# A change to a kernel

A Trainium2 kernel in raw Bass. Each change is traced through the code before it is run; then its result is given, and at the end why.

## The inputs

From the reference program:

~~~python
kernel_name = 'mk_cond_resid_d4_seqx_r4_10edf6'
~~~

The reference program's inputs, by name, type and shape:

~~~text
x: float32 [32, 64, 512]
itok_Bx257_0_4111: int32 [32, 257]
itok_B_37_3939: int32 [32]
itok_B_0_7: int32 [32]
itok_B_0_3: int32 [32]
itok_B_0_6: int32 [32]
L0_cond_Wq: float32 [512, 512]
L0_cond_Wk: float32 [256, 512]
L0_cond_Wv: float32 [256, 512]
L0_cond_Wo: float32 [512, 512]
L0_cond_q_norm_scale: float32 [64]
L0_cond_k_norm_scale: float32 [64]
L0_cond_k_blocks: float32 [4112, 4, 16, 64]
L0_cond_v_blocks: float32 [4112, 4, 16, 64]
L1_cond_weights: float32 [8, 64, 64]
L2_cond_W_base: float32 [512, 512]
L2_cond_Wt: float32 [512, 512]
L2_cond_A: float32 [4, 16, 512]
L2_cond_B_w: float32 [4, 512, 16]
L2_cond_Wp: float32 [512, 512]
L2_cond_scaling: float32 [4]
L3_cond_W: float32 [512, 512]
L3_cond_A: float32 [8, 16, 512]
L3_cond_Bm: float32 [8, 512, 16]
L3_cond_scalings: float32 [8]
~~~

## The kernel

This version passes the check below. Parts that the changes do not touch are left out, as marked.

~~~python
import concourse.bass as bass
from concourse import mybir
from contextlib import ExitStack
import numpy as np
NB, NT, D = 32, 64, 512
G, HD = 4, 64
BLOCK, WINDOW, NSLOT = 16, 256, 257
NPOOL = 16 * NSLOT
TILES = NB // 2
C = D // 128
WS = 21
NW = 5
WX = WS + NW
WK = WS * BLOCK
CH = 3
KP = WK // CH
SP_ = KP // BLOCK
NE2, NE3, RANK = 4, 8, 16
STAGES = 3
WINDOWS = 5
NONE = 1 << 20
NEG = 1.0e30
SHIFT = 271
WIN_COLS = 32 * WS
TABLE_ROWS = NB * NSLOT + WS - WS + 4
_WIDTHS = [[("ident", 128), ("same_batch", 128), ("of3", NE3)],
           [("order", NW * NW * NB), ("off", 1), ("toff", NW * BLOCK), ("code", 1), ("ones", NB)],
           [("inv", 32), ("tpos", 1), ("win", 1)]]
CONST, NCONST = {}, [0, 0, 0]
# ... lines 30 to 35 left out
    def put(name, a):
        k, c, w = CONST[name]
        t[k][:a.shape[0], c:c + w] = a.reshape(a.shape[0], w)
# ... lines 39 to 57 left out
def after(eng, sem, value):
    if value > 0:
        eng.wait_ge(sem, value)
def build(nc, xt, xtok, kvrows, wkv, wq, wo, qs, ks, w1, wbn, wt, a2t, b2t, wpt, s2, w3, a3t, b3t, s3,
          table, kvl, subj, ad2, ad3, const, constf, conste, masks, out):
    f32, i32, f16, f32r = mybir.dt.float32, mybir.dt.int32, mybir.dt.float16, mybir.dt.float32r
    ALU, ACT, AX = mybir.AluOpType, mybir.ActivationFunctionType, mybir.AxisListType.X
    ctx = ExitStack()
    with ctx:
        def sb(name, shape, dt=f32):
            return ctx.enter_context(nc.sbuf_tensor(name, shape, dt))
        def sem(name):
            return ctx.enter_context(nc.semaphore(name))
        newkv = nc.dram_tensor("newkv", [NB * NT + 1, 2 * G * HD], f32).ap()
        newkv_t = newkv[1:NB * NT + 1, :].rearrange("(n p) f -> n p f", p=128)
        utab2 = nc.dram_tensor("utab2", [NE3 * NE2, RANK, 512], f32).ap()
        utab3 = nc.dram_tensor("utab3", [NE3, RANK, 512], f32).ap()
        ttab2 = nc.dram_tensor("ttab2", [NE2, 128, C, 2 * RANK], f32).ap()
        ttab3 = nc.dram_tensor("ttab3", [NE3, 128, C, 2 * RANK], f32).ap()
        wtab = nc.dram_tensor("wtab", [8, NT, NT], f32).ap()
        cst = [sb("cst", [128, NCONST[0]]), sb("cst_few", [NB, NCONST[1]]), sb("cst_first", [128, NCONST[2]])]
        def con(name, rows=128):
            k, c, w = CONST[name]
            return cst[k][0:rows, c:c + w]
        ident = con("ident")
        wq_s = [sb(f"wq_{w}", [128, C, 512], f32r) for w in ("hi", "lo")]
        wo_s = [sb(f"wo_{w}", [128, C, 512], f32r) for w in ("hi", "lo")]
        wf_s = [sb(f"wf_{w}", [128, C, 512], f32r) for w in ("hi", "lo")]
# ... lines 86 to 91 left out
        def part(rows, words, dt=f32):
            v = windows[0:rows, at[0]:at[0] + words]
            at[0] += words
            return v if dt == f32 else v.bitcast(dt)
# ... lines 96 to 136 left out
        w1i = [sb(f"w1i{i}", [128, 128]) for i in range(2)]
# ... lines 138 to 154 left out
        def early(name, shape, dt=f32):
            return early_ctx.enter_context(nc.sbuf_tensor(name, shape, dt))
# ... lines 157 to 170 left out
        mask = [sb(f"mask{i}", [128, WK]) for i in range(3)]
        ot_s = [sb(f"ot_{w}", [128, 4, 128], f32r) for w in ("hi", "lo")]
        x1 = wbn_late[:, 0:512]
        xtok_s = stage[0]
        x2_s = [sb(f"x2_{w}", [128, C, 128], f32r) for w in ("hi", "lo")]
        xo = [w3_late[:, 1024 + 512 * i:1536 + 512 * i] for i in range(2)]
        zm = w3_late[:, 0:128]
        tsel = [sb(f"tsel{i}", [128, C, 4, 2 * RANK], f32r) for i in range(2)]
        usel = [stage[1][:], wbn_late[:, 512:1024]]
        banks = ctx.enter_context(nc.psum_tensor("banks", [128, 8, 512], f32))
        bank = [banks[:, i] for i in range(8)]
        sbk = bank[0:4]
        tb = bank[4:6]
        ob = bank[6]
        gb = bank[7]
        names = """l_first l_const l_few l_kvc l_kv l_ad l_scale l_table l_wbn l_w3 l_low l_wt l_wpt l_low3 l_w1tab
            set_dve zeroed row0_stored slot_ready blk_ready blkd_ready blkrow_mm blkrow_ev covered same_ready later_ready
            lose_mm wcode_ready win_mm rows_ready idx_ready tab_ready scale_ready sin_done qtab_ready meta_ready w1_ident
            ka_mm k_sq k_vc k_ss k_ms k_rstd k_t2 k_n k_rot
            wb_ident w3_ident split_hi split_lo up_mm up_ev t2_mm t2_hi t2_ev t3_mm t3_hi t3_ev ct_mm ct_ev u2f_mm u2f_ev
            b3_scaled comb_mm comb_ev wf_mm wf_hi wf_ev u_stored
            l_xtok xq_hi xq_lo q_mm q_sq q_ss q_ms q_rstd q_t2 q_n q_rot qt_mm qt_ev
            kt_mm kt_ev s_mm negs_ready exp_done rinv_ready norm_done pt_mm pt_ev pv_mm ot_hi ot_lo
            wo_mm x1_ready l1_mm x2_hi x2_lo z_mm z_ready out_mm xo_ready""".split()
        S = {n: sem(n) for n in names}
        l_wkv = [sem(f"l_wkv{i}") for i in range(C)]
        l_stage = [sem(f"l_stage{i}") for i in range(STAGES)]
        l_xt = [sem(f"l_xt{i}") for i in range(4)]
        l_mask = [sem(f"l_mask{i}") for i in range(3)]
        l_w1 = [sem(f"l_w1{i}") for i in range(2)]
        l_sel = [sem(f"l_sel{i}") for i in range(2)]
        kv_stored = [sem(f"kv_stored{i}") for i in range(2)]
        stored = [sem(f"stored{i}") for i in range(2)]
        kv_in = [sem(f"kv_in{i}") for i in range(WINDOWS)]
        block = ctx.enter_context(nc.Block())
        splits = [(w[0][:, c], w[1][:, c], src[:, c]) for w, src in ((wq_s, wq), (wo_s, wo)) for c in range(C)]
        PAIRS = TILES // 2
        HW = WX * NB // 2
        HR = WIN_COLS // 2
        def x_count(t):
            return 1 if t == 0 else 4 + t // 4 + (1 if t % 4 else 0)
        def table_half(eng, w, a):
            lo, hi = (nscale[w][:, 32 * h:32 * h + 32].unsqueeze(1).to_broadcast([128, TILES, 32]) for h in (0, 1))
            if a == 0:
                eng.tensor_tensor(costab[w][:, :, 0:32], cosx[:], lo, ALU.mult)
                return eng.tensor_tensor(costab[w][:, :, 32:64], cosx[:], hi, ALU.mult)
            eng.tensor_tensor(sintab[w][:, :, 32:64], sinx[:], lo, ALU.mult)
            return eng.tensor_tensor(sintab[w][:, :, 0:32], nsinx[:], hi, ALU.mult)
        def qb(t):
            return gb if t == 0 else sbk[3]
        def kpair(i):
            return banks[:, 2 * (i % 3):2 * (i % 3) + 2]
        @block.sync
        def _(sp):
            sp.dma_start(wkv_s[:, 0], wkv[:, 0]).then_inc(l_wkv[0], 16)
            sp.dma_start(xt_s[0][:], xt[0]).then_inc(l_xt[0], 16)
            for c in range(1, C):
                sp.dma_start(wkv_s[:, c], wkv[:, c]).then_inc(l_wkv[c], 16)
            for i in range(1, 4):
                sp.dma_start(xt_s[i][:], xt[i]).then_inc(l_xt[i], 16)
            for w, src in (("q", qs), ("k", ks)):
                sp.dma_start(nscale[w][:], src.partition_broadcast(128)).then_inc(S["l_scale"], 16)
            def load_split(k):
                after(sp, S["split_lo"], k - STAGES + 1)
                sp.dma_start(stage[k % STAGES][:], splits[k][2]).then_inc(l_stage[k % STAGES], 16)
            def load_keys_x(i):
                for n in (2 * i + 4, 2 * i + 5):
                    sp.wait_ge(S["ka_mm"], n - 3)
                    if n == 4:
                        sp.wait_ge(S["xq_lo"], 1)
                    sp.dma_start(xt_s[n % 4][:], xt[n]).then_inc(l_xt[n % 4], 16)
            def store_pair(i):
                sp.wait_ge(S["k_rot"], i + 1)
                sp.wait_ge(S["k_vc"], i + 1)
                for a in range(2):
                    sp.dma_start(newkv_t[2 * i + a], kvo[i % 2][:, a]).then_inc(kv_stored[i % 2], 16)
            def load_rows(dst, src, name):
                for c in range(C):
                    sp.dma_start(dst[:, c], src[:, c]).then_inc(S[name], 16)
            def spread_rows():
                sp.wait_ge(S["rows_ready"], 1)
                for s in range(SP_):
                    sp.dma_start(idx_all[BLOCK * s:BLOCK * s + BLOCK].rearrange("p (k c) b -> p k c b", k=2),
                                 rows.rearrange("p k (c s b) -> p k c s b", c=CH, s=SP_)[:, :, :, s, :]).then_inc(S["idx_ready"], 16)
# ... lines 255 to 283 left out
            def load_x(t):
                if t < 4:
                    sp.wait_ge(S["ka_mm"], TILES)
                else:
                    sp.wait_ge(S["xq_lo"], t - 3)
                sp.dma_start(xt_s[t % 4][:], xt[t]).then_inc(l_xt[t % 4], 16)
            def load_mask(b):
                after(sp, S["negs_ready"], 4 * (b - 2))
                o = sp.value_load(offi[0:1, b:b + 1], min_val=0, max_val=SHIFT)
                sp.dma_start(mask[b % 3][:], masks[:, bass.ds(o, WK)]).then_inc(l_mask[b % 3], 16)
            def load_tile(t):
                i = t % 2
                after(sp, S["l1_mm"], t - 1)
                for u in range(2):
                    s = sp.value_load(subj_s[0:1, 2 * t + u:2 * t + u + 1], min_val=0, max_val=7)
                    h = slice(64 * u, 64 * u + 64)
                    sp.dma_start(w1i[i][h, h], wtab[bass.ds(s, 1)].rearrange("a c n -> (a c) n")).then_inc(l_w1[i], 16)
                after(sp, S["out_mm"], t - 1)
                if t == 1:
                    sp.wait_ge(S["wf_mm"], C)
                for u in range(2):
# ... lines 305 to 310 left out
                    for l, tab, a in ((0, utab2, a23), (1, utab3, a3)):
                        sp.dma_start(usel[i][64 * u + 32 * l:64 * u + 32 * l + 32, :],
                                     tab[bass.ds(a, 1)].to_broadcast([2, RANK, 512])).then_inc(l_sel[i], 16)
            def store_out(t):
                sp.wait_ge(S["xo_ready"], t + 1)
                sp.dma_start(out[t], xo[t % 2]).then_inc(stored[t % 2], 16)
            sp.wait_ge(S["meta_ready"], 2)
            load_x(1)
            for i in range(2):
                sp.wait_ge(kv_stored[i], 32 * (PAIRS // 2))
            for b in range(3):
                load_mask(b)
            load_x(2)
            load_x(3)
            load_split(6)
            load_split(7)
            sp.wait_ge(S["w1_ident"], 1)
            sp.dma_start(wtab.rearrange("s c d -> c s d"), w1tab[:]).then_inc(S["u_stored"], 16)
            sp.wait_ge(S["t2_ev"], 1)
            sp.dma_start(ttab2.rearrange("e p c r -> p e (c r)"), t2tab[:].bitcast(f32).rearrange("p e c h r -> p e (c h r)")).then_inc(S["u_stored"], 16)
            sp.wait_ge(S["t3_ev"], 1)
            sp.dma_start(ttab3.rearrange("e p c r -> p e (c r)"), t3tab[:].bitcast(f32).rearrange("p e c h r -> p e (c h r)")).then_inc(S["u_stored"], 16)
            sp.wait_ge(S["b3_scaled"], 1)
            sp.dma_start(utab3, b3_s[:]).then_inc(S["u_stored"], 16)
            for j in range(NE3 // 2):
                sp.wait_ge(S["comb_ev"], j + 1)
                sp.dma_start(utab2[8 * j:8 * j + 8], u2c[j]).then_inc(S["u_stored"], 16)
            sp.wait_ge(S["u_stored"], 16 * 8)
            sp.wait_ge(S["split_lo"], len(splits))
            for k in range(NB):
                t = k // 2
                if k >= 1 and k + 2 < NB:
                    load_mask(k + 2)
                if k % 2 == 0:
                    if t >= 2:
                        store_out(t - 2)
                    load_tile(t)
                    if t + 4 < TILES:
                        load_x(t + 4)
                    after(sp, S["x1_ready"], t)
                    sp.dma_start(xtok_s[:], xtok[t]).then_inc(S["l_xtok"], 16)
            store_out(TILES - 2)
            store_out(TILES - 1)
            for i in range(2):
                sp.wait_ge(stored[i], 8 * TILES)
        @block.gpsimd
        def _(pool):
            P = nc.gpsimd
            P.memset(half[:], -0.5)
            P.memset(qt_s[1][:], 0.0)
            for i in range(2):
                P.memset(w1i[i][:], 0.0)
            P.memset(psum_p[0][:], 0.0).then_inc(S["zeroed"], 1)
            pool.wait_ge(S["zeroed"], 1)
            P.dma_start(newkv[0:1, :], qt_s[1][127:128]).then_inc(S["row0_stored"], 16)
            pool.wait_ge(S["slot_ready"], 1)
            for i in range(2):
                P.indirect_dma_start(blk_i[i][:], None, table, bass.IndirectOffsetOnAxis(ap=slots[:, i:i + 1], axis=0),
                                     bounds_check=NB * NSLOT + 3, oob_is_err=False).then_inc(S["l_table"], 16)
            pool.wait_ge(S["l_table"], 32)
            P.tensor_copy(blk[:, 0:WS], blk_i[0][:])
            P.tensor_copy(blk[:, WS:WX], blk_i[1][:, 0:NW]).then_inc(S["blk_ready"], 1)
            pool.wait_ge(S["blk_ready"], 1)
            pool.wait_ge(S["l_const"], 16)
            P.tensor_tensor(blkd.rearrange("p (s b) -> p s b", b=NB), blk[:].unsqueeze(2).to_broadcast([NB, WX, NB]),
                            con("ident", NB)[:, 0:NB].unsqueeze(1).to_broadcast([NB, WX, NB]), ALU.mult).then_inc(S["blkd_ready"], 1)
            def root(w, value, i):
                pool.wait_ge(S[w + "_ms"], value)
                P.tensor_tensor(rstd[i][:], ms[:], half[:], ALU.pow).then_inc(S[w + "_rstd"], 1)
            def split_low(k):
                pool.wait_ge(S["split_hi"], k + 1)
                P.tensor_tensor(splits[k][1], stage[k % STAGES][:], splits[k][0].bitcast(f32), ALU.subtract).then_inc(S["split_lo"], 1)
            pool.wait_ge(S["scale_ready"], 1)
            pool.wait_ge(S["sin_done"], 1)
            root("k", 1, 0)
            table_half(P, "q", 0)
            root("k", 2, 0)
            table_half(P, "q", 1).then_inc(S["qtab_ready"], 1)
# ... lines 389 to 400 left out
            def gather(b, new):
                i = b % WINDOWS
                if new:
                    pool.wait_ge(kv_in[i], 96 * (b // WINDOWS) + 48)
                for c in range(CH):
                    P.indirect_dma_start(
                        kv_s[i][:, c, :], None, newkv if new else kvrows,
                        bass.IndirectOffsetOnAxis(ap=idx_all[:, new * CH + c, b:b + 1], axis=0),
                        bounds_check=NB * NT if new else NPOOL * BLOCK - 1, oob_is_err=False,
                    ).then_inc(kv_in[i], 16)
            root("k", 7, 0)
# ... lines 412 to 424 left out
            def root_query(t):
                root("q", t + 1, 1)
            for k in range(NB):
# ... lines 428 to 434 left out
                if k + 4 < NB:
                    pool.wait_ge(S["pv_mm"], k)
                    gather(k + 4, 0)
                if k % 2 == 0 and k // 2 + 1 < TILES:
                    root_query(k // 2 + 1)
        @block.scalar
        def _(act):
            A = nc.scalar
# ... lines 443 to 447 left out
            def xq_high(t):
                act.wait_ge(l_xt[t % 4], 16 * x_count(t))
                after(act, S["q_mm"], t)
                A.activation(xq_s[0][:], xt_s[t % 4][:], ACT.Copy).then_inc(S["xq_hi"], 1)
            act.wait_ge(S["tab_ready"], 1)
            A.activation(sinx[:], rest[:], ACT.Sin)
# ... lines 454 to 456 left out
            def key_pair(i):
                act.wait_ge(S["ka_mm"], 2 * i + 2)
                after(act, S["k_ss"], i)
                A.activation(sq[:].rearrange("p (a g) d -> p a g d", a=2),
                             kpair(i)[:, :, 0:256].rearrange("p a (g d) -> p a g d", g=G), ACT.Square).then_inc(S["k_sq"], 1)
                after(act, kv_stored[i % 2], 32 * (i // 2))
                A.activation(kvo[i % 2][:, :, 256:512], kpair(i)[:, :, 256:512], ACT.Copy).then_inc(S["k_vc"], 1)
            def split_high(k):
                act.wait_ge(l_stage[k % STAGES], 16 * (k // STAGES + 1))
                A.activation(splits[k][0], stage[k % STAGES][:], ACT.Copy).then_inc(S["split_hi"], 1)
            def evac(dst, src, ready, done, value=1):
                act.wait_ge(S[ready], value)
                A.activation(dst, src, ACT.Copy).then_inc(S[done], 1)
            key_pair(0)
            for d, s in ((subj_s, subj), (ad2_s, ad2), (ad3_s, ad3)):
# ... lines 472 to 497 left out
            def keys_ev(b):
                for p in range(2):
                    act.wait_ge(S["kt_mm"], 2 * b + p + 1)
                    after(act, S["s_mm"], 4 * (b - 2) + 2 * p + 2)
                    A.activation(kt_s[b % 2][p][:], sbk[p][:, 0:WK], ACT.Copy).then_inc(S["kt_ev"], 1)
            def exps(b, g):
                act.wait_ge(S["negs_ready"], 4 * b + g + 1)
                after(act, S["norm_done"], 4 * (b - 2) + g + 1)
                pr = prob[b % 3][:, g, :]
                A.activation(pr, pr, ACT.Exp, bias=negmax[:, g:g + 1], scale=-1.0,
                             accum_out=psum_p[b % 2][:, g:g + 1]).then_inc(S["exp_done"], 1)
            def probs_ev(b, g):
                act.wait_ge(S["pt_mm"], 4 * b + g + 1)
                after(act, S["pv_mm"], b)
                A.activation(pt_s[g][:], tb[g % 2][0:KP, 0:CH * 128].rearrange("p (c q) -> p c q", c=CH),
                             ACT.Copy).then_inc(S["pt_ev"], 1)
            def attn_high(t):
                act.wait_ge(S["pv_mm"], 2 * t + 2)
                after(act, S["wo_mm"], t)
                A.activation(ot_s[0][:].rearrange("p k (u t) -> p u k t", u=2), ob[:].rearrange("p (u k t) -> p u k t", u=2, k=4),
                             ACT.Copy).then_inc(S["ot_hi"], 1)
            def query_square(t):
                act.wait_ge(S["q_mm"], t + 1)
                after(act, S["q_ss"], t)
                if t == 1:
                    act.wait_ge(S["k_ss"], PAIRS)
                A.activation(sq[:], qb(t)[:].rearrange("p (h d) -> p h d", h=8), ACT.Square).then_inc(S["q_sq"], 1)
            def queries_ev(t):
                act.wait_ge(S["qt_mm"], t + 1)
                after(act, S["s_mm"], 8 * (t - 1))
                A.activation(qt_s[t % 2][:], sbk[2][:], ACT.Copy).then_inc(S["qt_ev"], 1)
            def mixed_high(t):
                act.wait_ge(S["l1_mm"], t + 1)
                after(act, S["out_mm"], t)
                A.activation(x2_s[0][:], gb[:].rearrange("p (c t) -> p c t", c=C), ACT.Copy).then_inc(S["x2_hi"], 1)
            def out_ev(t):
                act.wait_ge(S["out_mm"], t + 1)
                after(act, stored[t % 2], 16 * (t // 2))
                A.activation(xo[t % 2], gb[:], ACT.Copy).then_inc(S["xo_ready"], 1)
            def fold_high(k):
                act.wait_ge(S["wf_mm"], k + 1)
                A.activation(wf_s[0][:, k], (gb if k else ob)[:], ACT.Copy).then_inc(S["wf_hi"], 1)
            queries_ev(0)
            evac(t3tab[:, :, :, 0].rearrange("p e c r -> p c e r"), tb[1][:].rearrange("p (c e r) -> p c e r", c=C, e=NE3), "t3_mm", "t3_hi")
            evac(ct[:], tb[0][:, 0:64], "ct_mm", "ct_ev")
            keys_ev(0)
            act.wait_ge(S["u2f_mm"], 1)
            A.activation(u2f, gb[:], ACT.Copy, scale=s2_s[:]).then_inc(S["u2f_ev"], 1)
            for g in range(G):
                exps(0, g)
# ... lines 548 to 550 left out
            for k in range(NB):
                t, n = k // 2, k + 1
                if k % 2 == 0:
                    if t >= 1:
                        attn_high(t - 1)
                    if t >= 2:
                        out_ev(t - 2)
                    if t + 1 < TILES:
                        query_square(t + 1)
                    keys_ev(n)
                    probs_ev(k, 0)
                    probs_ev(k, 1)
                    if k == 0:
                        fold_high(1)
                    probs_ev(k, 2)
                    probs_ev(k, 3)
                    for g in range(G):
                        exps(n, g)
                else:
                    if t >= 1:
                        mixed_high(t - 1)
                    else:
                        fold_high(2)
                    if t + 1 < TILES:
                        queries_ev(t + 1)
                    if n < NB:
                        keys_ev(n)
                    probs_ev(k, 0)
                    probs_ev(k, 1)
                    if t == 0:
                        fold_high(3)
                    if t + 2 < TILES:
                        xq_high(t + 2)
                    probs_ev(k, 2)
                    probs_ev(k, 3)
                    if n < NB:
                        for g in range(G):
                            exps(n, g)
            attn_high(TILES - 1)
            out_ev(TILES - 2)
            mixed_high(TILES - 1)
            out_ev(TILES - 1)
        @block.vector
        def _(dve):
            V = nc.vector
            n_set = [0]
            def link(ins):
                n_set[0] += 1
                ins.then_inc(S["set_dve"], 1)
                dve.wait_ge(S["set_dve"], n_set[0])
            dve.wait_ge(S["l_kvc"], 16)
            link(V.tensor_scalar(kvc[:, 1:2], kvc[:, 0:1], 4, None, ALU.arith_shift_right))
            V.tensor_copy(kvcf[:, 1:2], kvc[:, 0:1])
            link(V.tensor_copy(kvcf[:, 0:1], kvc[:, 1:2]))
            link(V.tensor_scalar(kvcf[:, 2:3], kvcf[:, 0:1], -16.0, 0.0, ALU.add, ALU.max))
            dve.wait_ge(S["l_first"], 16)
            V.tensor_tensor(kvcf[:, 3:4], kvcf[:, 2:3], con("win", NB), ALU.add)
            link(V.tensor_tensor(kvcf[:, 4:5], kvcf[:, 0:1], con("win", NB), ALU.add))
            V.tensor_copy(slots[:], kvcf[:, 3:5]).then_inc(S["slot_ready"], 1)
            link(V.scalar_tensor_tensor(kvcf[:, 5:6], kvcf[:, 0:1], -16.0, kvcf[:, 1:2], ALU.mult, ALU.add))
            dve.wait_ge(S["l_kv"], 16)
            V.tensor_scalar(kvi[:], kvb[:], 4, None, ALU.arith_shift_right)
            V.tensor_copy(pos[0:64, :], kvb[0:64].rearrange("p (n u) -> p n u", u=2)[:, :, 0])
            V.tensor_copy(kvf[:], kvb[:])
            link(V.tensor_copy(pos[64:128, :], kvb[64:128].rearrange("p (n u) -> p n u", u=2)[:, :, 1]))
            V.tensor_copy(k0f[:], kvi[:])
            link(V.tensor_scalar(pos[:], pos[:], con("tpos"), None, ALU.add))
            inv = con("inv").unsqueeze(1).to_broadcast([128, TILES, 32])
            link(V.tensor_tensor(ang[:], pos[:].unsqueeze(2).to_broadcast([128, TILES, 32]), inv, ALU.mult))
            MAGIC = 1.5 * 2.0 ** 23
            link(V.tensor_scalar(turns[:], ang[:], float(1.0 / (2.0 * np.pi)), MAGIC, ALU.mult, ALU.add))
            link(V.tensor_scalar(turns[:], turns[:], -MAGIC, None, ALU.add))
            c1 = 6.28125
            c2 = float(np.float32(np.round((2 * np.pi - c1) * 2.0 ** 22) / 2.0 ** 22))
            c3 = float(np.float32(2 * np.pi - c1 - c2))
            link(V.scalar_tensor_tensor(rest[:], turns[:], -c1, ang[:], ALU.mult, ALU.add))
            link(V.scalar_tensor_tensor(rest[:], turns[:], -c2, rest[:], ALU.mult, ALU.add))
            link(V.scalar_tensor_tensor(rest[:], turns[:], -c3, rest[:], ALU.mult, ALU.add))
            link(V.tensor_scalar(rest[:], rest[:], 3.1415925, -3.1415925, ALU.min, ALU.max))
            link(V.scalar_tensor_tensor(turns[:], rest[:], -1.0, rest[:], ALU.mult, ALU.max))
            V.tensor_scalar(turns[:], turns[:], -1.0, float(np.pi / 2), ALU.mult, ALU.add).then_inc(S["tab_ready"], 1)
            dve.wait_ge(S["l_few"], 16)
            link(V.tensor_scalar(wt_tok[:], con("toff", NB), kvcf[:, 5:6], None, ALU.subtract))
            link(V.tensor_scalar(wt_ge[:], wt_tok[:], 0.0, None, ALU.is_ge))
            link(V.scalar_tensor_tensor(cover[:], wt_tok[:], float(NT), wt_ge[:], ALU.is_lt, ALU.mult))
            V.scalar_tensor_tensor(code[:], wt_tok[:], con("code", NB), cover[:], ALU.add, ALU.mult).then_inc(S["covered"], 1)
            dve.wait_ge(S["l_scale"], 32)
            V.tensor_scalar(nscale["q"][:], nscale["q"][:], 1.0, None, ALU.add)
            V.tensor_scalar(nscale["k"][:], nscale["k"][:], 1.0, None, ALU.add).then_inc(S["scale_ready"], 1)
            dve.wait_ge(S["scale_ready"], 1)
            dve.wait_ge(S["sin_done"], 1)
# ... lines 642 to 645 left out
            def key_pair(i):
                dve.wait_ge(S["k_sq"], i + 1)
                V.reduce_sum(ss[:], sq[:], AX).then_inc(S["k_ss"], 1)
                dve.wait_ge(S["k_ss"], i + 1)
                V.tensor_scalar(ms[:], ss[:], 1.0 / HD, 1e-6, ALU.mult, ALU.add).then_inc(S["k_ms"], 1)
                dve.wait_ge(S["k_vc"], i + 1)
                after(dve, S["k_rot"], i)
# ... lines 653 to 658 left out
                dve.wait_ge(S["k_t2"], i + 1)
                V.tensor_tensor(t1[:], t1[:], t2[:], ALU.add).then_inc(S["k_n"], 1)
                dve.wait_ge(S["k_rstd"], i + 1)
                dve.wait_ge(S["k_n"], i + 1)
# ... lines 663 to 667 left out
            def index_first():
                dve.wait_ge(S["blkrow_ev"], 2)
                for j in range(NW - 2):
                    last = V.tensor_scalar(same[:, j, :], blkrow, blk[:, WS + j:WS + j + 1], None, ALU.is_equal)
                link(last)
            def index_later():
                dve.wait_ge(S["same_ready"], 1)
                V.tensor_tensor(later, same[:, :, WIN_COLS:], con("order", NB).rearrange("p (j e) -> p j e", j=NW),
                                ALU.mult).then_inc(S["later_ready"], 1)
            def index_code():
                dve.wait_ge(S["lose_mm"], 1)
                V.scalar_tensor_tensor(wcode[:], bank[6][0:NB, 0:NW * BLOCK], 0.0, code[:], ALU.is_equal, ALU.mult).then_inc(S["wcode_ready"], 1)
            def index_rows():
                dve.wait_ge(S["win_mm"], 1)
                for i in range(2):
                    h = slice(HR * i, HR * i + HR)
                    w = bank[6 + i][0:BLOCK, 0:HR]
                    has = (qrot, qt_s[0])[i][0:BLOCK, 0:HR]
                    V.tensor_scalar(none[:, h], w, 0.0, float(NONE), ALU.is_equal, ALU.mult)
                    link(V.tensor_scalar(has, w, 0.0, float(NONE), ALU.is_gt, ALU.mult))
                    V.tensor_tensor(rows[:, 1, h], w, none[:, h], ALU.add)
                    link(V.scalar_tensor_tensor(has, blkrow[0:BLOCK, h], float(BLOCK), has, ALU.mult, ALU.add))
                    last = V.tensor_scalar(rows[:, 0, h], has, con("off", BLOCK), None, ALU.add)
                last.then_inc(S["rows_ready"], 1)
            def meta():
                link(V.tensor_scalar(w0f[:], k0f[:], -16.0, 0.0, ALU.add, ALU.max))
                link(V.scalar_tensor_tensor(w0f[:], w0f[:], 16.0, kvf[:], ALU.mult, ALU.subtract))
                V.tensor_scalar(offi[:], w0f[:], float(SHIFT), None, ALU.add).then_inc(S["meta_ready"], 1)
                dve.wait_ge(S["l_ad"], 16 * 5)
                V.tensor_copy(adf[:, 0, :], ad2_s[:])
                link(V.tensor_copy(adf[:, 1, :], ad3_s[:]))
                link(V.scalar_tensor_tensor(adf[:, 2, :], adf[:, 1, :], float(NE2), adf[:, 0, :], ALU.mult, ALU.add))
                V.tensor_copy(pair_s[:], adf[:, 2, :]).then_inc(S["meta_ready"], 1)
                dve.wait_ge(S["l_w1tab"], 16)
                V.tensor_tensor(w1tab[:], w1tab[:], con("ident", NT)[:, 0:NT].unsqueeze(1).to_broadcast([NT, 8, 64]), ALU.add).then_inc(S["w1_ident"], 1)
            key_pair(0)
            key_pair(1)
# ... lines 705 to 713 left out
            key_pair(6)
            def low(hi, dst, src, ready, value, done):
                dve.wait_ge(S[ready], value)
                V.tensor_tensor(dst, src, hi.bitcast(f32), ALU.subtract).then_inc(S[done], 1)
            def split_low(k):
                dve.wait_ge(S["split_lo"], k)
                low(splits[k][0], splits[k][1], stage[k % STAGES][:], "split_hi", k + 1, "split_lo")
            def query_first(t):
                dve.wait_ge(S["q_sq"], t + 1)
                dve.wait_ge(S["k_rot"], min(7 + t, PAIRS))
                after(dve, S["q_rot"], t)
                src = qb(t)[:].rearrange("p (h d) -> p h d", h=8)
                cos, sin = (x["q"][:, t:t + 1, :] for x in (costab, sintab))
                V.tensor_tensor(t1[:], src, cos.to_broadcast([128, 8, 64]), ALU.mult)
                V.tensor_tensor(t2[:, :, 0:32], src[:, :, 32:64], sin[:, :, 0:32].to_broadcast([128, 8, 32]), ALU.mult)
                V.tensor_tensor(t2[:, :, 32:64], src[:, :, 0:32], sin[:, :, 32:64].to_broadcast([128, 8, 32]), ALU.mult).then_inc(S["q_t2"], 1)
            def query_sums(t):
                V.reduce_sum(ss[:], sq[:], AX).then_inc(S["q_ss"], 1)
                dve.wait_ge(S["q_ss"], t + 1)
                V.tensor_scalar(ms[:], ss[:], 1.0 / HD, 1e-6, ALU.mult, ALU.add).then_inc(S["q_ms"], 1)
                dve.wait_ge(S["q_t2"], t + 1)
                V.tensor_tensor(t1[:], t1[:], t2[:], ALU.add).then_inc(S["q_n"], 1)
            def query_last(t):
                after(dve, S["qt_mm"], t)
                dve.wait_ge(S["q_rstd"], t + 1)
                dve.wait_ge(S["q_n"], t + 1)
                V.tensor_tensor(qrot[:].rearrange("p (h d) -> p h d", h=8), t1[:],
                                rstd[1][:].unsqueeze(2).to_broadcast([128, 8, 64]), ALU.mult).then_inc(S["q_rot"], 1)
# ... lines 742 to 756 left out
            def xq_low(t):
                low(xq_s[0][:], xq_s[1][:], xt_s[t % 4][:], "xq_hi", t + 1, "xq_lo")
# ... lines 759 to 771 left out
            def soft(b, g):
                dve.wait_ge(l_mask[b % 3], 16 * (b // 3 + 1))
                dve.wait_ge(S["s_mm"], 4 * b + g + 1)
                after(dve, S["exp_done"], 4 * (b - 1) + g + 1)
                after(dve, S["pt_mm"], 4 * (b - 3) + g + 1)
                V.tensor_tensor_reduce(out=prob[b % 3][:, g, :], in0=sbk[g][:, 0:WK], in1=mask[b % 3][:],
                                       scale=-1.0 / 16, scalar=3.0e38, op0=ALU.add, op1=ALU.min,
                                       accum_out=negmax[:, g:g + 1]).then_inc(S["negs_ready"], 1)
            def scale(b, p):
                dve.wait_ge(S["exp_done"], 4 * b + 2 * p + 2)
                V.reciprocal(rinv[b % 2][:, 2 * p:2 * p + 2], psum_p[b % 2][:, 2 * p:2 * p + 2]).then_inc(S["rinv_ready"], 1)
                dve.wait_ge(S["rinv_ready"], 2 * b + p + 1)
                for g in (2 * p, 2 * p + 1):
                    pr = prob[b % 3][:, g, :]
                    V.tensor_scalar(pr, pr, rinv[b % 2][:, g:g + 1], None, ALU.mult).then_inc(S["norm_done"], 1)
            def attn_low(t):
                low(ot_s[0][:].rearrange("p k (u t) -> p u k t", u=2), ot_s[1][:].rearrange("p k (u t) -> p u k t", u=2),
                    ob[:].rearrange("p (u k t) -> p u k t", u=2, k=4), "ot_hi", t + 1, "ot_lo")
            def residual(t):
                dve.wait_ge(S["wo_mm"], t + 1)
                dve.wait_ge(S["l_xtok"], 16 * (t + 1))
                V.tensor_tensor(x1, gb[:], xtok_s[:], ALU.add).then_inc(S["x1_ready"], 1)
            def mixed_low(t):
                low(x2_s[0][:], x2_s[1][:], gb[:].rearrange("p (c t) -> p c t", c=C), "x2_hi", t + 1, "x2_lo")
            def ranks(t):
                dve.wait_ge(S["z_mm"], t + 1)
                V.tensor_tensor(zm, tb[0][:, 0:128], con("same_batch"), ALU.mult).then_inc(S["z_ready"], 1)
            def fold_low(k):
                low(wf_s[0][:, k], wf_s[1][:, k], (gb if k else ob)[:], "wf_hi", k + 1, "wf_ev")
            def combine(j):
                dve.wait_ge(S["comb_mm"], j + 1)
                dve.wait_ge(S["u2f_ev"], 1)
                V.scalar_tensor_tensor(u2c[j], tb[j % 2][:], s2_s[:], u2f, ALU.mult, ALU.add).then_inc(S["comb_ev"], 1)
            for g in range(G):
                soft(0, g)
# ... lines 807 to 815 left out
            for k in range(NB):
                t, n = k // 2, k + 1
                if k >= 1:
                    scale(k, 0)
                if k % 2 == 1 and t >= 1:
                    mixed_low(t - 1)
                if k >= 1:
                    scale(k, 1)
                if k % 2 == 0:
                    if t >= 1:
                        attn_low(t - 1)
                    if t + 1 < TILES:
                        query_first(t + 1)
                        query_sums(t + 1)
                    if t >= 1:
                        residual(t - 1)
                    if k == 0:
                        fold_low(1)
                    for g in range(G):
                        soft(n, g)
                    if t + 1 < TILES:
                        query_last(t + 1)
                else:
                    if t == 0:
                        fold_low(2)
                        fold_low(3)
                    if t + 2 < TILES:
                        xq_low(t + 2)
                    if n < NB:
                        for g in range(G):
                            soft(n, g)
                    if t >= 1:
                        ranks(t - 1)
            attn_low(TILES - 1)
            residual(TILES - 1)
            mixed_low(TILES - 1)
            ranks(TILES - 1)
        @block.tensor
        def _(pe):
            mm = nc.tensor.matmul
            def dense(to, lhs, rhs):
                for c in range(C):
                    last = mm(to, lhs(c), rhs(c), start=(c == 0), stop=(c == C - 1))
                return last
            def dense3(to, lhs, rhs, more=False):
                for c in range(C):
                    for a, b in ((0, 0), (0, 1), (1, 0)):
                        last = mm(to, lhs(a, c), rhs(b, c), start=(c == 0 and a == b), stop=(c == C - 1 and a == 1 and not more))
                return last
            def key_tile(n):
                i = n // 2
                pe.wait_ge(l_xt[n % 4], 16 * (n // 4 + 1))
                if n % 2 == 0:
                    after(pe, S["k_vc"], i - 2)
                    after(pe, S["k_t2"], i - 2)
                to = kpair(i)[:, n % 2]
                for c in range(C):
                    if n == 0:
                        pe.wait_ge(l_wkv[c], 16)
                    last = mm(to, xt_s[n % 4][:, c, :], wkv_s[:, c, :], start=(c == 0), stop=(c == C - 1))
                last.then_inc(S["ka_mm"], 1)
            def queries(t):
                pe.wait_ge(S["xq_lo"], t + 1)
                after(pe, S["negs_ready"], 8 * t - 4)
                dense3(qb(t)[:], lambda p, c: xq_s[p][:, c, :], lambda p, c: wq_s[p][:, c, :]).then_inc(S["q_mm"], 1)
            def queries_t(t):
                pe.wait_ge(S["q_rot"], t + 1)
                after(pe, S["negs_ready"], 8 * t - 1)
                o = sbk[2][:].rearrange("p (a v q t) -> p a q v t", a=2, v=2, q=2)
                for k in range(4):
                    last = nc.tensor.transpose(o[:, k // 2, k % 2], qrot[:, 128 * k:128 * k + 128], ident)
                last.then_inc(S["qt_mm"], 1)
            def index_blocks():
                pe.wait_ge(S["blkd_ready"], 1)
                pe.wait_ge(S["l_few"], 16)
                for i in range(2):
                    last = mm(bank[6 + i][0:NB, 0:HW], con("ones", NB), blkd[:, HW * i:HW * i + HW], start=True, stop=True)
                last.then_inc(S["blkrow_mm"], 1)
            def index_lose():
                pe.wait_ge(S["later_ready"], 1)
                pe.wait_ge(S["covered"], 1)
                for j in range(NW):
                    for k in range(NW):
                        last = mm(bank[6][0:NB, BLOCK * j:BLOCK * j + BLOCK], later[:, k, NB * j:NB * j + NB],
                                  cover[:, BLOCK * k:BLOCK * k + BLOCK], start=(k == 0), stop=(k == NW - 1))
                last.then_inc(S["lose_mm"], 1)
            def index_win():
                pe.wait_ge(S["wcode_ready"], 1)
                for i in range(2):
                    for j in range(NW):
                        last = mm(bank[6 + i][0:BLOCK, 0:HR], wcode[:, BLOCK * j:BLOCK * j + BLOCK], same[:, j, HR * i:HR * i + HR],
                                  start=(j == 0), stop=(j == NW - 1))
                last.then_inc(S["win_mm"], 1)
# ... lines 909 to 924 left out
            def turned(to, w, r, n):
                for k in range(C):
                    last = dense(to[:, n * k:n * k + n], lambda c: w[:, c, 128 * k:128 * k + 128], lambda c: r[:, c, :])
                return last
# ... lines 929 to 947 left out
            def combined(j):
                pe.wait_ge(S["ct_ev"], 2)
                pe.wait_ge(S["b3_scaled"], 1)
                pe.wait_ge(S["t3_ev"], 1)
                after(pe, S["comb_ev"], j - 1)
                mm(tb[j % 2][:], ctm[:, 2 * j:2 * j + 2, :], b3_s[:], start=True, stop=True).then_inc(S["comb_mm"], 1)
            def fold(k):
                after(pe, S["wf_ev"], k)
                if k == 1:
                    pe.wait_ge(S["u2f_ev"], 1)
                dense((gb if k else ob)[:], lambda c: wbn_s[:, c, 128 * k:128 * k + 128], lambda c: w3_s[:, c, :]).then_inc(S["wf_mm"], 1)
            def keys_t(b):
                pe.wait_ge(kv_in[b % WINDOWS], 96 * (b // WINDOWS + 1))
                after(pe, S["negs_ready"], 4 * b)
                for p in range(2):
                    for c in range(CH):
                        last = nc.tensor.transpose(sbk[p][:, KP * c:KP * c + KP], kv_s[b % WINDOWS][:, c, 128 * p:128 * p + 128],
                                                   ident[0:KP, 0:KP])
                    last.then_inc(S["kt_mm"], 1)
            def scores(b):
# ... lines 968 to 974 left out
                for g in range(G):
                    p, h = g // 2, g % 2
                    r = slice(64 * h, 64 * h + 64)
                    cols = slice(256 * p + 128 * u, 256 * p + 128 * u + 128)
                    mm(sbk[g][:, 0:WK], qt_s[t % 2][r, cols], kt_s[b % 2][p][r, :], start=True, stop=True).then_inc(S["s_mm"], 1)
            def probs_t(b, g):
                pe.wait_ge(S["norm_done"], 4 * b + g + 1)
                after(pe, S["pt_ev"], 4 * b + g - 1)
                if g == 0 and b % 2 == 0:
                    after(pe, S["z_ready"], b // 2 - 1)
                for c in range(CH):
                    last = nc.tensor.transpose(tb[g % 2][0:KP, 128 * c:128 * c + 128], prob[b % 3][:, g, KP * c:KP * c + KP], ident)
                last.then_inc(S["pt_mm"], 1)
            def values(b):
                t, u = b // 2, b % 2
                after(pe, S["ot_lo"], t)
                for p in range(2):
                    pe.wait_ge(S["pt_ev"], 4 * b + 2 * p + 2)
                    for c in range(CH):
                        for h in range(2):
                            g = 2 * p + h
                            col = 256 * u + 128 * p
                            last = mm(ob[64 * h:64 * h + 64, col:col + 128], kv_s[b % WINDOWS][:, c, 256 + 64 * g:320 + 64 * g],
                                      pt_s[g][:, c, :], start=(c == 0), stop=(c == CH - 1))
                last.then_inc(S["pv_mm"], 1)
            def project(t):
                pe.wait_ge(S["ot_lo"], t + 1)
                if t == 0:
                    pe.wait_ge(S["wf_ev"], C)
                after(pe, S["xo_ready"], t)
                dense3(gb[:], lambda p, c: ot_s[p][:, c, :], lambda p, c: wo_s[p][:, c, :]).then_inc(S["wo_mm"], 1)
            def mix(t):
                pe.wait_ge(S["x1_ready"], t + 1)
                pe.wait_ge(l_w1[t % 2], 32 * (t // 2 + 1))
                for c in range(C):
                    last = mm(gb[:, 128 * c:128 * c + 128], x1[:, 128 * c:128 * c + 128], w1i[t % 2][:], start=True, stop=True)
                last.then_inc(S["l1_mm"], 1)
            def base(t):
                pe.wait_ge(S["x2_lo"], t + 1)
                dense3(gb[:], lambda p, c: x2_s[p][:, c, :], lambda p, c: wf_s[p][:, c, :], more=True)
            def ranks(t, b):
                pe.wait_ge(l_sel[t % 2], 128 * (t // 2 + 1))
                pe.wait_ge(S["x2_lo"], t + 1)
                pe.wait_ge(S["pt_ev"], min(4 * b + 3, 4 * NB))
                for a in range(2):
                    for c in range(C):
                        last = mm(tb[0][:, 0:128], tsel[t % 2][:, c].rearrange("p v r -> p (v r)"), x2_s[a][:, c, :],
                                  start=(a == 0 and c == 0), stop=(a == 1 and c == C - 1))
                last.then_inc(S["z_mm"], 1)
            def up(t):
                pe.wait_ge(S["z_ready"], t + 1)
                mm(gb[:], zm, usel[t % 2][:, :], start=False, stop=True).then_inc(S["out_mm"], 1)
            keys_t(0)
            scores(0)
# ... lines 1029 to 1034 left out
            for k in range(NB):
                t, n = k // 2, k + 1
                if k % 2 == 0:
# ... lines 1038 to 1042 left out
                    if t >= 1:
                        project(t - 1)
                    if k == 0:
                        fold(1)
                    probs_t(k, 2)
                    probs_t(k, 3)
                    scores(n)
                    if k == 0:
                        pe.wait_ge(S["wf_ev"], 1)
                    values(k)
                else:
                    if t >= 1:
                        mix(t - 1)
                    else:
                        fold(2)
                    if t + 1 < TILES:
                        queries_t(t + 1)
                    if n < NB:
                        keys_t(n)
                    probs_t(k, 0)
                    probs_t(k, 1)
                    if t >= 1:
                        base(t - 1)
                    else:
                        fold(3)
                    probs_t(k, 2)
                    probs_t(k, 3)
                    if n < NB:
                        scores(n)
                    if t >= 1:
                        ranks(t - 1, k)
                    values(k)
                    if t >= 1:
                        up(t - 1)
            end = TILES - 1
            project(end)
            mix(end)
            base(end)
            ranks(end, NB)
            up(end)
def kernel(x, itok_Bx257_0_4111, itok_B_37_3939, itok_B_0_7, itok_B_0_3, itok_B_0_6,
           L0_cond_Wq, L0_cond_Wk, L0_cond_Wv, L0_cond_Wo, L0_cond_q_norm_scale, L0_cond_k_norm_scale,
           L0_cond_k_blocks, L0_cond_v_blocks, L1_cond_weights, L2_cond_W_base, L2_cond_Wt, L2_cond_A,
           L2_cond_B_w, L2_cond_Wp, L2_cond_scaling, L3_cond_W, L3_cond_A, L3_cond_Bm, L3_cond_scalings):
    import concourse.bacc as bacc
    from concourse.bass_utils import run_bass_kernel_spmd
    def chunks(a):
        a = np.asarray(a)
        return np.ascontiguousarray(a.reshape(-1, 128, a.shape[1]).transpose(1, 0, 2))
    x = np.asarray(x)
    xf = x.reshape(TILES, 128, D)
    wq = np.asarray(L0_cond_Wq).T.reshape(D, 2, 2, 2, HD)
    wo = np.asarray(L0_cond_Wo).T.reshape(2, 2, 2, HD, D)
    rows = np.concatenate([np.asarray(a).transpose(0, 2, 1, 3).reshape(NPOOL * BLOCK, G * HD)
                           for a in (L0_cond_k_blocks, L0_cond_v_blocks)], axis=1)
    const, constf, conste, masks = constants()
    arrays = dict(
        xt=np.ascontiguousarray(xf.reshape(TILES, 128, C, 128).transpose(0, 3, 2, 1)),
        xtok=np.ascontiguousarray(xf),
        kvrows=rows,
        wkv=chunks(np.concatenate([np.asarray(L0_cond_Wk), np.asarray(L0_cond_Wv)], axis=0).T),
        wq=chunks(wq.transpose(0, 1, 3, 2, 4).reshape(D, 512)),
        wo=chunks(wo.transpose(0, 2, 1, 3, 4).reshape(512, D)),
        qs=np.asarray(L0_cond_q_norm_scale), ks=np.asarray(L0_cond_k_norm_scale),
        w1=np.asarray(L1_cond_weights),
        wbn=chunks(np.asarray(L2_cond_W_base)),
        wt=chunks(L2_cond_Wt),
        a2t=chunks(np.asarray(L2_cond_A).reshape(NE2 * RANK, D).T),
        b2t=chunks(np.asarray(L2_cond_B_w).transpose(1, 0, 2).reshape(D, NE2 * RANK)),
        wpt=chunks(np.asarray(L2_cond_Wp).T),
        s2=np.tile(np.repeat(np.asarray(L2_cond_scaling), RANK), 2)[:, None],
        w3=chunks(np.asarray(L3_cond_W).T),
        a3t=chunks(np.asarray(L3_cond_A).reshape(NE3 * RANK, D).T),
        b3t=np.ascontiguousarray(np.asarray(L3_cond_Bm).transpose(0, 2, 1).reshape(NE3 * RANK, D)),
        s3=np.repeat(np.asarray(L3_cond_scalings), RANK)[:, None],
        table=np.lib.stride_tricks.sliding_window_view(
            np.concatenate([np.asarray(itok_Bx257_0_4111).reshape(-1), np.zeros(WS + 3, np.int32)]), WS),
        kvl=np.asarray(itok_B_37_3939), subj=np.asarray(itok_B_0_7),
        ad2=np.asarray(itok_B_0_3), ad3=np.asarray(itok_B_0_6),
        const=const, constf=constf, conste=conste, masks=masks,
    )
    arrays = {n: np.ascontiguousarray(a) for n, a in arrays.items()}
    nc = bacc.Bacc("TRN2", target_bir_lowering=False, num_devices=1)
    args = {n: nc.dram_tensor(n + "_dram", a.shape, mybir.dt.from_np(a.dtype), kind="ExternalInput").ap()
            for n, a in arrays.items()}
    out = nc.dram_tensor("out_dram", (TILES, 128, D), mybir.dt.float32, kind="ExternalOutput").ap()
    build(nc, out=out, **args)
    r = run_bass_kernel_spmd(nc, [{n + "_dram": a for n, a in arrays.items()}], core_ids=[0])
    return r.results[0]["out_dram"].reshape(NB, NT, D)
~~~

## The check

Each version is built for the chip and then run in the instruction-level simulator with its race detector on. The run must end, and the outputs must be finite and agree with the reference within bounds. A version can fail by a data race, a semaphore race, a deadlock, NaN or inf, wrong values, a read of memory that it has not written, or a refusal by the build. The simulator fills memory that was never written with NaN and refuses most reads of bytes that still belong to an earlier tile. The race detector takes semaphore waits and drains, with what follows from them, as order. Queue order serves between TensorE's matmuls and transposes, except in the row-tile case below; on another engine it does not order a compute instruction's write after an earlier compute instruction's read, whatever the distance. It also counts as data races, when nothing orders them, two engines on one PSUM bank and 32-partition quadrant, reads included; two matmuls from different row tiles of one tiling mode into one bank and quadrant; and two Pool instructions in which different Q7 cores both read or both write the same 16 partitions, the cores being counted from each operand's start partition. A wait on an engine's compute instruction covers its earlier compute instructions. Most reads of SBUF or PSUM bytes last written under another tensor's name are refused, padding included.

## Change 1, to the kernel above

~~~diff
--- before.py
+++ after.py
@@ -218,6 +218,13 @@
             return eng.tensor_tensor(sintab[w][:, :, 0:32], nsinx[:], hi, ALU.mult)
         def qb(t):
             return gb if t == 0 else sbk[3]
+        end = TILES - 1
+        def end_attn(h):
+            return ob[:].rearrange("p (u k t) -> p u k t", u=2, k=4)[:, :, 2 * h:2 * h + 2]
+        def end_tokens(o, h):
+            return o[:, 2 * h:2 * h + 2].rearrange("p k (u t) -> p u k t", u=2)
+        def end_mixed(h):
+            return sbk[1][:, 256 * h:256 * h + 256].rearrange("p (c t) -> p c t", c=2)
         def kpair(i):
             return banks[:, 2 * (i % 3):2 * (i % 3) + 2]
         @block.sync
@@ -350,9 +357,11 @@
                     after(sp, S["x1_ready"], t)
                     sp.dma_start(xtok_s[:], xtok[t]).then_inc(S["l_xtok"], 16)
             store_out(TILES - 2)
-            store_out(TILES - 1)
+            for h in range(2):
+                sp.wait_ge(S["xo_ready"], TILES + h)
+                sp.dma_start(out[TILES - 1][:, 256 * h:256 * h + 256], xo[1][:, 256 * h:256 * h + 256]).then_inc(stored[1], 16)
             for i in range(2):
-                sp.wait_ge(stored[i], 8 * TILES)
+                sp.wait_ge(stored[i], 8 * TILES + 16 * i)
         @block.gpsimd
         def _(pool):
             P = nc.gpsimd
@@ -586,10 +595,19 @@
                     if n < NB:
                         for g in range(G):
                             exps(n, g)
-            attn_high(TILES - 1)
-            out_ev(TILES - 2)
-            mixed_high(TILES - 1)
-            out_ev(TILES - 1)
+            act.wait_ge(S["pv_mm"], NB)
+            act.wait_ge(S["wo_mm"], end)
+            for h in range(2):
+                A.activation(end_tokens(ot_s[0], h), end_attn(h), ACT.Copy).then_inc(S["ot_hi"], 1)
+            out_ev(end - 1)
+            for h in range(2):
+                act.wait_ge(S["l1_mm"], TILES + h)
+                act.wait_ge(S["out_mm"], end)
+                A.activation(x2_s[0][:, 2 * h:2 * h + 2], end_mixed(h), ACT.Copy).then_inc(S["x2_hi"], 1)
+            for h in range(2):
+                act.wait_ge(S["out_mm"], TILES + h)
+                after(act, stored[1], 16 * (end // 2))
+                A.activation(xo[1][:, 256 * h:256 * h + 256], sbk[2][:, 256 * h:256 * h + 256], ACT.Copy).then_inc(S["xo_ready"], 1)
         @block.vector
         def _(dve):
             V = nc.vector
@@ -846,10 +864,16 @@
                             soft(n, g)
                     if t >= 1:
                         ranks(t - 1)
-            attn_low(TILES - 1)
-            residual(TILES - 1)
-            mixed_low(TILES - 1)
-            ranks(TILES - 1)
+            for h in range(2):
+                low(end_tokens(ot_s[0], h), end_tokens(ot_s[1], h), end_attn(h), "ot_hi", TILES + h, "ot_lo")
+            for h in range(2):
+                dve.wait_ge(S["wo_mm"], TILES + h)
+                dve.wait_ge(S["l_xtok"], 16 * TILES)
+                cols = slice(256 * h, 256 * h + 256)
+                V.tensor_tensor(x1[:, cols], sbk[0][:, cols], xtok_s[:, cols], ALU.add).then_inc(S["x1_ready"], 1)
+            for h in range(2):
+                low(x2_s[0][:, 2 * h:2 * h + 2], x2_s[1][:, 2 * h:2 * h + 2], end_mixed(h), "x2_hi", TILES + h, "x2_lo")
+            ranks(end)
         @block.tensor
         def _(pe):
             mm = nc.tensor.matmul
@@ -1074,12 +1098,39 @@
                     values(k)
                     if t >= 1:
                         up(t - 1)
-            end = TILES - 1
-            project(end)
-            mix(end)
-            base(end)
+            def project_end():
+                pe.wait_ge(S["negs_ready"], 4 * NB)
+                for h in range(2):
+                    cols = slice(256 * h, 256 * h + 256)
+                    for c in range(C):
+                        pe.wait_ge(S["ot_lo"], TILES + c // 2)
+                        for a, b in ((0, 0), (0, 1), (1, 0)):
+                            last = mm(sbk[0][:, cols], ot_s[a][:, c, :], wo_s[b][:, c, cols], start=(c == 0 and a == b), stop=(c == C - 1 and a == 1))
+                    last.then_inc(S["wo_mm"], 1)
+            def mix_end():
+                pe.wait_ge(l_w1[end % 2], 32 * (end // 2 + 1))
+                for h in range(2):
+                    pe.wait_ge(S["x1_ready"], TILES + h)
+                    for c in (2 * h, 2 * h + 1):
+                        last = mm(sbk[1][:, 128 * c:128 * c + 128], x1[:, 128 * c:128 * c + 128], w1i[end % 2][:], start=True, stop=True)
+                    last.then_inc(S["l1_mm"], 1)
+            def base_end(h):
+                pe.wait_ge(S["x2_lo"], TILES + h)
+                for c in (2 * h, 2 * h + 1):
+                    for a, b in ((0, 0), (0, 1), (1, 0)):
+                        mm(sbk[2][:], x2_s[a][:, c, :], wf_s[b][:, c, :], start=(c == 0 and a == b), stop=False)
+            def up_end():
+                pe.wait_ge(S["z_ready"], TILES)
+                for h in range(2):
+                    cols = slice(256 * h, 256 * h + 256)
+                    mm(sbk[2][:, cols], zm, usel[end % 2][:, cols], start=False, stop=True).then_inc(S["out_mm"], 1)
+            project_end()
+            mix_end()
+            base_end(0)
+            pe.wait_ge(S["x2_lo"], TILES + 1)
             ranks(end, NB)
-            up(end)
+            base_end(1)
+            up_end()
 def kernel(x, itok_Bx257_0_4111, itok_B_37_3939, itok_B_0_7, itok_B_0_3, itok_B_0_6,
            L0_cond_Wq, L0_cond_Wk, L0_cond_Wv, L0_cond_Wo, L0_cond_q_norm_scale, L0_cond_k_norm_scale,
            L0_cond_k_blocks, L0_cond_v_blocks, L1_cond_weights, L2_cond_W_base, L2_cond_Wt, L2_cond_A,
~~~

### Trace

1. The diff, in order.
 - Helpers: `end = 15`. `end_attn(h)` views `ob` (bank 6), `end_tokens` views `ot_s`, and `end_mixed` views `sbk[1]` (bank 1).
 - sync: the last store becomes two halves from `xo[1]`; waits on `xo_ready` 16 and 17; final wait on `stored[i]` is `128 + 16*i`.
 - scalar: the tail is split in halves: `ot_hi` twice, `out_ev(14)`, `x2_hi` twice from bank 1, `xo_ready` twice from `sbk[2]` (bank 2).
 - vector: the tail is split: `ot_lo` twice, `x1_ready` twice from `sbk[0]` (bank 0), `x2_lo` twice, then `ranks(15)`.
 - tensor: `project_end` writes bank 0, `mix_end` bank 1, `base_end`/`up_end` bank 2; `ranks(end, NB)` (bank 4) runs between the two base halves.

2. Shapes. `ob` is p (u k t) with u=2, k=4, t=64; `[:, :, 2h:2h+2]` gives [128,2,2,64]. `end_tokens(o,h)` takes `o[:, 2h:2h+2]`, [128,2,128], and rearranges to [128,2,2,64]. These agree. `end_mixed(h)` is [128,2,128], as is `x2_s[0][:, 2h:2h+2]`. The output halves are 256 wide on both sides. DMA touches only SBUF and DRAM, and the engines on PSUM are PE, ACT and DVE, all legal. ACT and DVE write only SBUF here.

3. Does any count fall short? Before the tail each per-tile semaphore holds 15, from tiles 0 to 14.
 - `ot_hi`: 15, then 16 and 17. `low(..., TILES + h, ...)` waits for 16 and 17.
 - `ot_lo`: 15, then 16 and 17. `pe.wait_ge(S["ot_lo"], TILES + c // 2)` asks 16 for c=0,1 and 17 for c=2,3.
 - `wo_mm`: ACT's first wait is 15, met by `project(14)` at k=30; DVE waits for 16 and 17.
 - `x1_ready`, `l1_mm`, `x2_hi` and `x2_lo` each go to 16 then 17, matching their waits.
 - `out_mm`: `up(14)` at k=31 makes 15, enough for `out_ev(14)` and the `end` wait; `up_end` makes 16 and 17.
 - `xo_ready`: `out_ev(14)` gives 15, the halves 16 and 17. sync waits 15, 16, 17.
 - `stored[1]`: seven odd tiles give 112, two halves add 32, total 144 = 128+16. `stored[0]` has eight stores, 128.
 No wait is short and no cycle appears: each stage waits only on the stage before it.

4. Are banks 0 to 2 free when the tail takes them? `pe.wait_ge(S["negs_ready"], 4 * NB)` asks for 128, reached by `soft(31,3)`. That follows the reads of banks 0 to 3 by `soft(31,g)`. ACT's evacuations of keys (banks 0 and 1) come before the scores of block 31 in those banks, though part of `scores` is left out. `queries_ev(15)` reads bank 2 in trip k=29, and `exps` for block 30, which `soft(31,g)` waits for, come later on ACT. DVE's last use of bank 3 is not touched by the tail. Entry to the banks closes on the `negs_ready` wait as far as printed lines show.

5. Accumulation flags. In bank 0 the h=1 group starts only after h=0 has stopped, so clearing the bank's written bits costs no partial sum; the Trainium skill's "PSUM — Partial Sum Buffer" says such a start clears bits, not data. In bank 1 every matmul is complete in itself. In bank 2 `base_end(0)` starts the bank at c=0, and all later matmuls, both halves of `up_end` included, add onto set bits. `ranks(end, NB)` starts in bank 4 and does not disturb bank 2. Values come out right if the timing is respected.

6. The first place where halves overlap: bank 6. ACT issues
 `A.activation(end_tokens(ot_s[0], h), end_attn(h), ACT.Copy).then_inc(S["ot_hi"], 1)`
 for h=0 and h=1 with no wait between them. DVE issues `low(... end_attn(h), "ot_hi", TILES + h, "ot_lo")`. With h=0 its wait is 16, met when ACT's first half completes. DVE then reads bank 6, k=0,1, on all 128 partitions. ACT's second half reads bank 6, k=2,3, on all 128 partitions, and nothing makes it wait for DVE. Does any line order the pair? ACT's second half would need a wait on `ot_lo`; its only preceding waits are `pv_mm` 32 and `wo_mm` 15. DVE's first read would need `ot_hi` 17; it asks for 16. Neither exists. The columns are disjoint, but the check counts two engines on one bank and quadrant, reads included. The removed `attn_high(15)` read the whole bank before its one increment, so DVE's `attn_low(15)` followed it all. This is an unordered pair on every schedule.

7. Bank 0, PE against DVE. After c=3 of h=0, `last.then_inc(S["wo_mm"], 1)` makes 16. DVE then runs `V.tensor_tensor(x1[:, cols], sbk[0][:, cols], xtok_s[:, cols], ALU.add)` on columns 0 to 255. PE goes on with h=1 into columns 256 to 511 of the same bank. Its waits there are `ot_lo` 16 and 17, both raised by DVE before its residual read, and already met. So a PE write and a DVE read share bank 0 in all four quadrants with no order. This is the pairing the same PSUM page describes as a collision error, disjoint columns included.

8. Bank 1. `mix_end` raises `l1_mm` to 16 after c=0,1. ACT then copies `end_mixed(0)` while PE, released by `x1_ready` 17, writes c=2,3 of bank 1. `x1_ready` 17 depends on DVE's second residual, not on ACT's read. Next, `x2_hi` 16 lets DVE read `end_mixed(0)` while ACT reads `end_mixed(1)`. Both pairs are unordered.

9. Bank 2. In `up_end` the h=0 matmul raises `out_mm` to 16 and ACT reads columns 0 to 255; the h=1 matmul follows at once with no wait into columns 256 to 511. Same fault.

10. SBUF side, briefly. `ot_s[0]` is rewritten after `wo_mm` 15, and DVE's write of `ot_s[1]` follows through `ot_hi`. `x1` is rewritten after `mix(14)`, covered by the later `wo_mm` 16 on PE. `x2_s` is rewritten after `out_mm` 15, again carried to DVE by `x2_hi`. `xo[1]` waits for `stored[1]` 112, all seven earlier stores. `zm` is written by `ranks(end)` after `z_mm` 16, which PE raises later than `up(14)`. No byte-level overlap is left open here.

11. Weighing. Counts, shapes and accumulation hold, so neither a hang nor wrong arithmetic leads. The split shares one bank between halves at every stage. The first met is bank 6, ACT's second half against DVE's first; then PE against DVE in bank 0. Both are unordered by the printed lines, whatever the schedule. The forecast is a data race by PSUM bank conflict.

Verdict before the run: it fails with a data race (chance of passing: 3 in 100).

### Result

The version failed with a data race.

~~~text
PsumBankConflict: PSUM bank conflict (core 0): DVE READ(banks) and the earlier Activation READ(banks) both use PSUM bank 6, partitions 0-31, and nothing orders them: the earlier instruction is Activation instruction #463 and engine DVE is only synchronized with Activation instructions through #462.
Prior Instruction I-4709 : ACT Activation out=[dt.float32r@ot_hi_set+256:[[512, 128], [64, 2], [128, 2], [1, 64]]] in=[dt.float32@banks_set+3200:[[4096, 128], [256, 2], [1, 128]], 0, 1, 0] func=ActivationFunctionType.Copy  update:S[ot_hi]++1
Current Instruction I-6343 : DVE TensorTensor wait:S[ot_hi]>=16 out=[dt.float32r@ot_lo_set:[[512, 128], [64, 2], [128, 2], [1, 64]]] in=[dt.float32@banks_set+3072:[[4096, 128], [256, 2], [1, 128]], dt.float32@ot_hi_set:[[512, 128], [64, 2], [128, 2], [1, 64]]] op=AluOpType.subtract  update:S[ot_lo]++1
~~~

## Trying a fix

Step 6 found this: ACT #463, the second `ot_hi` half, reads bank 6 while DVE waits only for `ot_hi` 16. DVE must wait for 17. Steps 7 to 9 name the same slip in banks 0, 1 and 2, which needs separate banks or a later wait.

~~~diff
--- before.py
+++ after.py
@@ -225,5 +225,5 @@
             return o[:, 2 * h:2 * h + 2].rearrange("p k (u t) -> p u k t", u=2)
         def end_mixed(h):
-            return sbk[1][:, 256 * h:256 * h + 256].rearrange("p (c t) -> p c t", c=2)
+            return (sbk[1], tb[1])[h][:, 256 * h:256 * h + 256].rearrange("p (c t) -> p c t", c=2)
         def kpair(i):
             return banks[:, 2 * (i % 3):2 * (i % 3) + 2]
@@ -606,5 +606,5 @@
                 A.activation(x2_s[0][:, 2 * h:2 * h + 2], end_mixed(h), ACT.Copy).then_inc(S["x2_hi"], 1)
             for h in range(2):
-                act.wait_ge(S["out_mm"], TILES + h)
+                act.wait_ge(S["out_mm"], TILES + 1)
                 after(act, stored[1], 16 * (end // 2))
                 A.activation(xo[1][:, 256 * h:256 * h + 256], sbk[2][:, 256 * h:256 * h + 256], ACT.Copy).then_inc(S["xo_ready"], 1)
@@ -866,10 +866,10 @@
                         ranks(t - 1)
             for h in range(2):
-                low(end_tokens(ot_s[0], h), end_tokens(ot_s[1], h), end_attn(h), "ot_hi", TILES + h, "ot_lo")
+                low(end_tokens(ot_s[0], h), end_tokens(ot_s[1], h), end_attn(h), "ot_hi", TILES + 1, "ot_lo")
             for h in range(2):
                 dve.wait_ge(S["wo_mm"], TILES + h)
                 dve.wait_ge(S["l_xtok"], 16 * TILES)
                 cols = slice(256 * h, 256 * h + 256)
-                V.tensor_tensor(x1[:, cols], sbk[0][:, cols], xtok_s[:, cols], ALU.add).then_inc(S["x1_ready"], 1)
+                V.tensor_tensor(x1[:, cols], (sbk[0], sbk[3])[h][:, cols], xtok_s[:, cols], ALU.add).then_inc(S["x1_ready"], 1)
             for h in range(2):
                 low(x2_s[0][:, 2 * h:2 * h + 2], x2_s[1][:, 2 * h:2 * h + 2], end_mixed(h), "x2_hi", TILES + h, "x2_lo")
@@ -1106,5 +1106,5 @@
                         pe.wait_ge(S["ot_lo"], TILES + c // 2)
                         for a, b in ((0, 0), (0, 1), (1, 0)):
-                            last = mm(sbk[0][:, cols], ot_s[a][:, c, :], wo_s[b][:, c, cols], start=(c == 0 and a == b), stop=(c == C - 1 and a == 1))
+                            last = mm((sbk[0], sbk[3])[h][:, cols], ot_s[a][:, c, :], wo_s[b][:, c, cols], start=(c == 0 and a == b), stop=(c == C - 1 and a == 1))
                     last.then_inc(S["wo_mm"], 1)
             def mix_end():
@@ -1113,5 +1113,5 @@
                     pe.wait_ge(S["x1_ready"], TILES + h)
                     for c in (2 * h, 2 * h + 1):
-                        last = mm(sbk[1][:, 128 * c:128 * c + 128], x1[:, 128 * c:128 * c + 128], w1i[end % 2][:], start=True, stop=True)
+                        last = mm((sbk[1], tb[1])[h][:, 128 * c:128 * c + 128], x1[:, 128 * c:128 * c + 128], w1i[end % 2][:], start=True, stop=True)
                     last.then_inc(S["l1_mm"], 1)
             def base_end(h):
~~~

DVE follows both ACT reads of bank 6. Projection halves use banks 0 and 3, mixing halves 1 and 5, and ACT reads bank 2 after both `up_end` matmuls. `negs_ready` 128 frees bank 3 and `pt_ev` 128 frees bank 5. All increments stay, and no wait forms a cycle. The remaining risk is a hazard through left-out lines or the halved `stored[1]` increments, which appear ordered. Chance of passing: 88 in 100.

The patched version stopped with an error in the simulator.

~~~text
RuntimeError: I-9321: start=False matmul into banks outside an open accumulation group in that PSUM bank (none started, already stopped, or the data belongs to another group): missing start=True?
~~~

### A second try, on top of the first

The run shows no bank conflict; the first fault no longer shows, and one that it hid does. Instruction I-9321 is a `start=False` matmul with no open group in its bank. `base_end(0)` opens bank 2 at c=0 and every base matmul has `stop=False`. `up_end` then runs h=0 with `stop=True`, which closes the group, and h=1 with `start=False`, which finds it stopped. The message names no bank, but the other tail groups each start with `start=True`. The change's split of `up` set this off. A repair is one closing matmul over the columns that the base opened. ACT already waits for both halves, so one full-width matmul loses no overlap; `out_mm` then ends at 16, and ACT's wait must ask for that.

~~~diff
--- before.py
+++ after.py
@@ -606,5 +606,5 @@
                 A.activation(x2_s[0][:, 2 * h:2 * h + 2], end_mixed(h), ACT.Copy).then_inc(S["x2_hi"], 1)
             for h in range(2):
-                act.wait_ge(S["out_mm"], TILES + 1)
+                act.wait_ge(S["out_mm"], TILES)
                 after(act, stored[1], 16 * (end // 2))
                 A.activation(xo[1][:, 256 * h:256 * h + 256], sbk[2][:, 256 * h:256 * h + 256], ACT.Copy).then_inc(S["xo_ready"], 1)
@@ -1122,7 +1122,5 @@
             def up_end():
                 pe.wait_ge(S["z_ready"], TILES)
-                for h in range(2):
-                    cols = slice(256 * h, 256 * h + 256)
-                    mm(sbk[2][:, cols], zm, usel[end % 2][:, cols], start=False, stop=True).then_inc(S["out_mm"], 1)
+                mm(sbk[2][:], zm, usel[end % 2][:, :], start=False, stop=True).then_inc(S["out_mm"], 1)
             project_end()
             mix_end()
~~~

Bank 2 now has one group, opened at c=0 and closed by a matmul of the same 512 columns, as `up` does in bank 7. `out_mm` reaches 16, the value ACT's two output copies now wait for, and nothing else waits for 17. The copies and stores stay in halves. The remaining risk is a later fault, such as the halved `stored[1]` increments, that the simulator had not yet reached. Chance of passing: 89 in 100.

The patched version passed the check.

The passing run shows no bank conflict and no `start=False` matmul outside an open group; it was not a run on a chip, and it tested no hunk alone. The patch cures both faults. It gives up ACT's overlap of `ot_hi` with DVE's `low`, ACT's copy of the first half of bank 2 beside the second `up_end` half, and the split of `up` itself. Projection, mixing, output copies and stores stay in halves.

## Why change 1 failed

The rule that decides the first fault is stated by the check: two engines on one bank and quadrant need an order, reads included. Before the change, `attn_high` read the whole bank in one instruction before its only increment, and `attn_low` waited for it.

The second fault has its rule in the simulator's message: here the `start=False` matmul of the second half of `up_end` needs an accumulation group that is open in its bank. Before the change, `up` closed the group of bank 7 with one matmul of full width, so nothing followed the stop. On a chip the PSUM page of the Trainium skill gives the stop flag no observable effect, so there the second half would still have added onto set bits. For this second fault the last try satisfies the simulator and mends nothing that a chip would compute wrongly.

The first fault can harm on a chip: the same page reports ScalarE-read with VectorE-read on one bank and quadrant raising the collision error, disjoint columns included, with mostly wrong data. This kernel on a chip: not run.

The trace in hindsight. The forecast was right. Step 6 decided it and named the reported pair.

One sentence of step 3 is inexact: before the tail `xo_ready` holds 14, not 15, since the loop ends with `out_ev(13)` and `out_ev(14)` is in the tail. The count given for it in that step's own list, 15 after `out_ev(14)`, is right, so nothing that follows changes.

Steps 5 and 11 let the accumulation pass. They followed the written bits, but the simulator also follows whether a group is open, and it refused the second half of `up_end` once the first conflict was gone. Neither step asked what `stop=True` on the first half does to the second.

Steps 7 to 9 named further conflicts in banks 0, 1 and 2, which no run reported, since the first try mended them together with bank 6. The patched version has none of them: projection halves use banks 0 and 3, mixing halves 1 and 5, and ACT reads bank 2 only after its last matmul. ACT's earlier reads of bank 5 are covered by the `pt_ev` wait for 128 in `values(31)`. Step 4 rested partly on the left-out lines of `scores`.

To carry over. When a tail stage is split into halves so that engines overlap, check for each PSUM bank whether one engine's second half can run beside another's first. Disjoint columns do not help: the halves need separate banks, separate 32-partition quadrants, or a wait that orders the two accesses. Check too that only the last matmul into a shared accumulation group carries the stop.
